# A change to a kernel

A Trainium2 kernel in raw Bass. Each change is traced through the code before it is run; then its result is given, and at the end why.

## The inputs

From the reference program:

~~~python
kernel_name = 'mk_flamingo_gated_d4_seqx_r8_2ff7d9'
~~~

The reference program's inputs, by name, type and shape:

~~~text
x: float32 [4, 512, 128]
ctx_1024: float32 [4, 154, 128]
mask_BxSxS2_bf0: bool [4, 512, 154]
g_xattn: float32 [4]
g_ffn: float32 [4]
L0_xattn_ln1_g: float32 [128]
L0_xattn_ln1_b: float32 [128]
L0_xattn_ln2_g: float32 [128]
L0_xattn_ln2_b: float32 [128]
L0_xattn_Wq: float32 [128, 1024]
L0_xattn_Wkv: float32 [128, 2048]
L0_xattn_Wo: float32 [1024, 128]
L0_ffn_gate_w: float32 [8, 128]
L0_ffn_gate_b: float32 [8]
L0_ffn_expert_bias: float32 [8]
L0_ffn_w1: float32 [8, 128, 512]
L0_ffn_b1: float32 [8, 512]
L0_ffn_w2: float32 [8, 512, 128]
L0_ffn_b2: float32 [8, 128]
L1_xattn_Wq: float32 [128, 128]
L1_xattn_bq: float32 [128]
L1_xattn_Wk: float32 [128, 128]
L1_xattn_bk: float32 [128]
L1_xattn_Wv: float32 [128, 128]
L1_xattn_bv: float32 [128]
L1_ffn_in_proj_w: float32 [384, 128]
L1_ffn_in_proj_b: float32 [384]
L1_ffn_out_w: float32 [128, 128]
L1_ffn_out_b: float32 [128]
L1_ffn_ln1_g: float32 [128]
L1_ffn_ln1_b: float32 [128]
L1_ffn_router_w: float32 [8, 128]
L1_ffn_router_b: float32 [8]
L1_ffn_w1: float32 [8, 128, 128]
L1_ffn_b1: float32 [8, 128]
L1_ffn_w2: float32 [8, 128, 128]
L1_ffn_b2: float32 [8, 128]
L1_ffn_ln2_g: float32 [128]
L1_ffn_ln2_b: float32 [128]
L2_xattn_Wq: float32 [128, 128]
L2_xattn_bq: float32 [128]
L2_xattn_Wk: float32 [128, 128]
L2_xattn_bk: float32 [128]
L2_xattn_Wv: float32 [128, 128]
L2_xattn_bv: float32 [128]
L2_xattn_Wo: float32 [128, 128]
L2_xattn_bo: float32 [128]
L2_ffn_w1_w: float32 [512, 128]
L2_ffn_w1_s: float32 [512]
L2_ffn_w2_w: float32 [512, 128]
L2_ffn_w2_s: float32 [512]
L2_ffn_h1_w: float32 [512, 512]
L2_ffn_h1_s: float32 [512]
L2_ffn_h2_w: float32 [512, 512]
L2_ffn_h2_s: float32 [512]
L2_ffn_w3_w: float32 [128, 512]
L2_ffn_w3_s: float32 [128]
L3_xattn_qkv_w: float32 [384, 128]
L3_xattn_qkv_b: float32 [384]
L3_xattn_sa_out_w: float32 [128, 128]
L3_xattn_sa_out_b: float32 [128]
L3_xattn_in_proj_w: float32 [384, 128]
L3_xattn_in_proj_b: float32 [384]
L3_xattn_mha_out_w: float32 [128, 128]
L3_xattn_mha_out_b: float32 [128]
L3_xattn_lin1_w: float32 [512, 128]
L3_xattn_lin1_b: float32 [512]
L3_xattn_lin2_w: float32 [128, 512]
L3_xattn_lin2_b: float32 [128]
L3_xattn_ln1_g: float32 [128]
L3_xattn_ln1_b: float32 [128]
L3_xattn_ln2_g: float32 [128]
L3_xattn_ln2_b: float32 [128]
L3_xattn_ln3_g: float32 [128]
L3_xattn_ln3_b: float32 [128]
L3_ffn_sim_matrix: float32 [128, 16]
L3_ffn_gates: float32 [16]
L3_ffn_q_proj: float32 [16, 128, 64]
L3_ffn_k_proj: float32 [16, 128, 64]
L3_ffn_v_proj: float32 [16, 128, 64]
L3_ffn_o_proj: float32 [16, 64, 128]
~~~

## The kernel

This version passes the check below. Parts that the changes do not touch are left out, as marked.

~~~python
from contextlib import ExitStack
import numpy as np
import concourse.bass as bass
from concourse import mybir
ALU = mybir.AluOpType
ACT = mybir.ActivationFunctionType
F32 = mybir.dt.float32
BF16 = mybir.dt.bfloat16
U8 = mybir.dt.uint8
I32 = mybir.dt.int32
U16 = mybir.dt.uint16
AX_X = mybir.AxisListType.X
P = 128
BATCH, SEQ, CTX = 4, 512, 154
TOKENS = BATCH * SEQ
TILES = TOKENS // P
QT = SEQ // P
# ... lines 18 to 26 left out
PAIRS = H0 // 2
# ... lines 28 to 43 left out
WEIGHTS = [
    {
# ... lines 46 to 48 left out
        "wo": (1024, lambda i: _kt(i["L0_xattn_Wo"])),
# ... lines 50 to 69 left out
    {
        "wq": (P, lambda i: i["L2_xattn_Wq"].T), "wk": (P, lambda i: i["L2_xattn_Wk"].T),
        "wv": (P, lambda i: i["L2_xattn_Wv"].T), "wo": (P, lambda i: i["L2_xattn_Wo"].T),
# ... lines 73 to 106 left out
    at, out = 0, {}
# ... lines 108 to 141 left out
    for part in range(3):
# ... lines 143 to 149 left out
SUBS = BATCH * PAIRS * 2 * QT
UNITS = SUBS // 4
GROUPS0 = BATCH * PAIRS
ONCE = {"similarity": "router_steps", "router_gate": "router_steps", "square": "router_steps", "squares": "router_steps",
        "bq_scaled": "filled", "bv_wide": "filled", "clear_shift": "filled", "context_rest": "filled", "ones": "filled",
        "clear": "filled", "tokens": "filled", "four_times": "filled", "wo_low": "filled", "mixed_low": "low_b", "summed": "router_steps", "ranked": "routed",
        "places": "placed", "tile_stats": "ve", "gathered": "low_b", "padded": "router_steps", "relative": "router_steps", "delta": "router_steps",
        "mix": "router_steps", "gates": "gate_steps", "gate_exp": "gate_steps"}
# ... lines 158 to 175 left out
class Kernel:
# ... lines 177 to 198 left out
    def mark(self, name, *key, n=1):
        of = self.family(name)
        self.count[of] = self.count.get(of, 0) + n
        self.times[name] = self.times.get(name, 0) + n
        key = key or (self.times[name],)
        assert self.counting != ((name, *key) in self.value_of), (name, key)
        self.value_of[(name, *key)] = self.count[of]
        return self.s[of]
    def at(self, name, *key):
        return self.s[self.family(name)], 1 if self.counting else self.value_of[(name, *key)]
# ... lines 209 to 211 left out
    def bank(self, pe, k, *event, n=1):
        old = {}
        for i in range(k, k + n):
            if i in self.freed:
                old[self.freed[i]] = True
            self.freed[i] = event
        for name, *key in old:
            pe.wait_ge(*self.at(name, *key))
        return self.psum[:, k * BANK:(k + n) * BANK]
    def bank_of(self, k, width=BANK):
        return self.psum[:, k * BANK:k * BANK + width]
# ... lines 223 to 243 left out
    def memory(self, const_widths, const_b_widths):
        nc, d = self.nc, self.dram
        self.psum = self.ctx.enter_context(nc.psum_tensor("banks", [P, 8 * BANK], F32))
# ... lines 247 to 255 left out
        self.gates = self.sb("gates", [P, 8])
# ... lines 257 to 274 left out
        for k, (slot, base) in enumerate([("a", 0), ("b", 0), ("c", 0), ("c", 386), ("c", 386 + 2576),
# ... lines 276 to 278 left out
            self.w.append({name: self.slots[slot][:, base + a:base + a + m] for name, (a, m) in at.items()})
            self.weight_plan.append((self.slots[slot][:, base:base + n], d[f"weights{k}"]))
# ... lines 281 to 289 left out
    def x_done(self, stage, b):
        return [("x0", QT * b + QT), ("x1", b), ("x2", b), ("x3", b), ("x4", 2 * b + 1), ("x5", b),
# ... lines 292 to 298 left out
        d, mark = self.dram, self.mark
# ... lines 300 to 315 left out
    def moments(self, ve, key, src, room, n=QT, r=P):
# ... lines 317 to 344 left out
    def scale(self, ve, key, src, dst, room, n=QT, r=P, gain=None, bias=None):
# ... lines 346 to 365 left out
    def turn(self, pe, key, src, bank, norm=None, rows=P):
# ... lines 367 to 372 left out
    def turned(self, ac, key, dst, bank, width=SEQ, scale=None, shift=None):
# ... lines 374 to 378 left out
    def follow_turn(self, pe, stage, b, bank=7):
        self.turn(pe, ("follow", stage, b), self.xn[:, self.rows_of(b), :], bank, ("follow", stage, b))
    def follow_turned(self, ac, stage, b, bank=7):
# ... lines 382 to 384 left out
    def products(self, pe, out, left, right, start, stop):
        for n, (a, b) in enumerate(((0, 0), (0, 1), (1, 0))):
            m = pe.matmul(out, left(a), right(b), start=start and n == 0, stop=stop and n == 2)
        return m
    def add_to_x(self, ve, t, psum, gate, row, factor=None, op=ALU.add):
        x, g, room = self.x[:, t, :], self.gates[:, gate:gate + 1], self.scratch[:, t % 4, :]
# ... lines 391 to 399 left out
        ve.wait_ge(*self.own("ve", ve.tensor_reduce(top, values, AX_X, ALU.max)))
        ve.wait_ge(*self.own("ve", ve.tensor_tensor(hot, values, top.unsqueeze(2).to_broadcast(wide), ALU.is_equal)))
        ve.wait_ge(*self.own("ve", ve.tensor_tensor(key, hot, places, ALU.mult)))
        ve.wait_ge(*self.own("ve", ve.tensor_reduce(best, key, AX_X, ALU.max)))
# ... lines 404 to 419 left out
    def image_memory(self):
# ... lines 421 to 431 left out
        self.inverse = [self.place(4) for _ in range(2)]
        self.spread = [self.place(2, 2, D0) for _ in range(2)]
        self.neg_max = [self.place(1) for _ in range(4)]
        self.mixed = self.place(PAIRS, SEQ)
        self.probs_parts = [t.rearrange("p h t n -> p (h t n)").bitcast(BF16).rearrange("p (h t n s) -> p h t n s", h=2, t=KT0 - 1, s=2)
                            for t in self.probs_t]
        self.weights_low = self.later[:, 0:1536].bitcast(BF16)
        self.x_parts = [self.later[:, a:a + SEQ].bitcast(BF16).rearrange("p (s n) -> p s n", s=2) for a in (1536, 1536 + SEQ)]
        wide = (BATCH - 1) * CTX + 2 * P
        self.ctxn_parts = self.later[:, 1536 + 2 * SEQ:1536 + 2 * SEQ + wide].bitcast(BF16).rearrange("p (s n) -> p s n", s=2)
        self.slot = [self.psum[:, 0:2 * BANK], self.psum[:, 2 * BANK:4 * BANK]]
        self.bank_a, self.bank_b = self.psum[:, 4 * BANK:5 * BANK], self.psum[:, 5 * BANK:6 * BANK]
        self.out_bank, self.side = self.psum[:, 6 * BANK:7 * BANK], self.psum[:, 7 * BANK:8 * BANK]
    def image_chores(self, i):
        out = []
        norm = lambda at, names: {**{at + t: (names[0], t) for t in range(QT)}, at + 4: (names[1], 0), at + 5: (names[2], 0),
                                  **{at + 6 + 2 * t: (names[3], t) for t in range(QT)}}
        for b in range(1, BATCH):
            steps = {**norm(0, ("once", "once_close", "once_power", "once_scale")), **norm(14, ("again", "again_close", "again_power", "again_scale")),
                     28: ("columns", 0), 29: ("x_low", 0)}
            first = (5, 37, 8 * PAIRS + 37)[b - 1]
            if i - first in steps:
                out.append((steps[i - first][0], b, steps[i - first][1]))
        for b in range(BATCH - 1):
            steps = {**norm(0, ("measure", "measure_close", "measure_power", "scale")), 14: ("follow", 0)}
            first = 8 * PAIRS * (b + 1) + 13
            if i - first in steps:
                out.append((steps[i - first][0], b, steps[i - first][1]))
        route = i - 8 * PAIRS * (BATCH - 1) - 30
        if route in (0, 3):
            out.append((("logits", None, None, "ranks")[route], 0, 0))
        elif route in range(5, 5 + 2 * ROUTED, 2):
            out.append(("send", (route - 5) // 2, 0))
# ... lines 465 to 473 stand in the diff
        return i // 4, i // 8, i // 8 // PAIRS, i // 8 % PAIRS, i % 4 // 2, i % 2
    def image_back(self, i):
        back, part = i // 4 - 2, i % 4
        return (back, part) if 0 <= back < UNITS and part in (0, 2) else (None, 0)
    def image_parts(self, n):
        w, p = self.w[0], n % PAIRS
        high = lambda name, at: w[name][:, at:at + P].bitcast(BF16).rearrange("p (n s) -> p n s", s=2)[:, :, 1]
        low = lambda at: self.weights_low[:, at:at + P]
        return ((high("wq", p * P), low(p * P)), (high("wkv", p * P), low(1024 + p * P)),
                (high("wkv", 1024 + p * P), low(2048 + p * P)), self.x_parts[n // PAIRS % 2])
    def in_room(self, b, k):
        return self.once_room[:, 2 * b + k, :]
    def image_pe(self, pe):
        w = self.w[0]
        pe.wait_ge(*self.at("dma_const", 16))
        self.turn(pe, ("in", 0), self.xn[:, 0:QT, :], 0, ("in", 0, 1))
        pe.wait_ge(*self.at("normed", "ctx", 0))
        self.turn(pe, ("ctxn", 0), self.ctxn[:, 0:QT, :], 1)
        self.turn(pe, ("ctxn", 1), self.ctxn[:, QT:QT + 1, :], 2, ("ctx", 1), CTX_LAST)
        self.turn(pe, ("ctx", 0), self.ctx_rows[:, 0:QT, :], 3)
        self.turn(pe, ("ctx", 1), self.ctx_rows[:, QT:QT + 1, :], 6, None, CTX_LAST)
        pe.wait_ge(*self.at("dma_weights0", 16))
        for part in range(4):
            self.image_project_pe(pe, 0, part)
        for i in self.image_steps():
            for what, b, _ in self.image_chores(i):
                if what == "columns":
                    self.turn(pe, ("in", b), self.xn[:, self.rows_of(b), :], 5, ("in", b, 1))
                elif what == "follow":
                    self.follow_turn(pe, 0, b, 5)
                elif what == "logits":
# ... lines 505 to 519 stand in the diff
            if back is not None:
                self.image_weigh_pe(pe, back, ((0, 1, 2), None, (3, 4))[part])
                if part == 2:
                    pe.wait_ge(*self.at("spread", back + 1))
                    for j in (0, 1):
# ... lines 525 to 530 stand in the diff
                self.image_project_pe(pe, i // 8 + 1, i % 8 // 2)
    def image_project_pe(self, pe, n, part):
        side, b = self.side, n // PAIRS
        queries, keys, values, x = self.image_parts(n)
        if part == 0:
            pe.wait_ge(*self.at("x_low0", b))
            pe.wait_ge(*self.at("weight_low", n % PAIRS // 4, 0))
            self.bank(pe, 7, "q_low", n + 1)
            m = self.products(pe, side, lambda s: queries[s], lambda s: x[:, s, :], True, True)
        elif part == 1:
            pe.wait_ge(*self.at("weight_low", n % PAIRS // 4, 1))
            self.bank(pe, 7, "k_low", 2 * n + 1)
            m = self.products(pe, side, lambda s: keys[s], lambda s: x[:, s, :], True, True)
        elif part == 2:
            self.bank(pe, 7, "v_low", 4 * n + 3)
            if n == 0:
                pe.wait_ge(*self.at("ctxn_low", 1))
                pe.wait_ge(*self.at("padded", 1))
            pe.wait_ge(*self.at("weight_low", n % PAIRS // 4, 2))
            c, c0 = self.ctxn_parts, b * CTX
            self.products(pe, side[:, 0:CTX], lambda s: keys[s], lambda s: c[:, s, c0:c0 + CTX], True, True)
            self.products(pe, side[:, 2 * P:3 * P], lambda s: c[:, s, c0:c0 + P], lambda s: values[s], True, True)
            if n % PAIRS == 0:
                pe.wait_ge(*self.at("four_times", b))
            for h in (0, 1):
                cols = slice(64 * h, 64 * h + 64)
                m = self.products(pe, side[:, 3 * P:4 * P][:, cols], lambda s: self.ctx_last[:, s, 32 * h:32 * h + P], lambda s: values[s][:, cols], True, True)
        else:
            self.bank(pe, 7, "v_low", 4 * n + 4)
            for t in range(QT):
                m = self.products(pe, side[:, t * P:(t + 1) * P], lambda s: x[:, s, t * P:(t + 1) * P], lambda s: values[s], True, True)
        m.then_inc(self.mark("projected"))
    def in_place(self, n, h):
        return self.at(f"dma_head{n % 2}{h}", 48 * (n // 2 + 1))
    def image_scores_pe(self, pe, i):
# ... lines 566 to 574 left out
        m.then_inc(self.mark("scores"))
# ... lines 576 to 591 left out
    def image_weigh_pe(self, pe, u, tiles):
        n = u // 2
        if tiles[0] == 0:
            pe.wait_ge(*self.at("low_a", 4 * u + 3))
            pe.wait_ge(*self.at("v_low", 4 * n + 4))
            self.bank(pe, 6, "mixed", u + 1)
# ... lines 598 to 600 left out
        orders = ((0, 1), (1, 1), (0, 0))
        for t in tiles:
            for which, (of_values, of_probs) in enumerate(orders):
                for h in (0, 1):
                    pe.matmul(self.out_bank[64 * h:64 * h + 64, 0:2 * P], self.v[n % 3][:, t, of_values, 64 * h:64 * h + 64],
                              self.probs_parts[u % 2][:, h, t, :, of_probs], start=t == 0 and which == 0, stop=False, skip_group_check=True)
        if tiles[-1] == KT0 - 2:
            rest = self.halves(self.rest_t[u % 2])
            for of_values, of_probs in orders:
                for j in (0, 1):
                    m = pe.matmul(self.out_bank[:, j * P:(j + 1) * P], self.v[n % 3][:, KT0 - 1 + j, of_values, :], rest[:, :, of_probs],
                                  start=False, stop=(of_values, of_probs) == orders[-1], skip_group_check=True)
            m.then_inc(self.mark("weighed"))
    def image_ve(self, ve):
        x, xn = self.x, self.xn
        for v in self.v:
            ve.memset(v[:, KT0 - 2:, :, :], 0.0)
        ve.memset(self.ctxn_parts[:, :, CTX_ROWS:], 0.0).then_inc(self.mark("padded"))
        ve.wait_ge(*self.at("dma_x0", 16))
        self.moments(ve, ("in", 0, 0), x[:, 0:QT, :], self.in_room(0, 0))
        self.scale(ve, ("in", 0, 0), x[:, 0:QT, :], xn[:, 0:QT, :], self.in_room(0, 0))
        ve.wait_ge(*self.at("normed", "in", 0, 0))
        self.moments(ve, ("in", 0, 1), xn[:, 0:QT, :], self.in_room(0, 1))
        self.scale(ve, ("in", 0, 1), xn[:, 0:QT, :], xn[:, 0:QT, :], self.in_room(0, 1))
        ve.wait_ge(*self.at("dma_ctx", 32))
        a, z = slice(0, QT), slice(QT, QT + 1)
        self.moments(ve, ("ctx", 0), self.ctx_rows[:, a, :], self.ctx_room[0])
        self.scale(ve, ("ctx", 0), self.ctx_rows[:, a, :], self.ctxn[:, a, :], self.ctx_room[0])
        self.moments(ve, ("ctx", 1), self.ctx_rows[:, z, :], self.ctx_room[1][:, 0:ROOM], 1, CTX_LAST)
        self.scale(ve, ("ctx", 1), self.ctx_rows[:, z, :], self.ctxn[:, z, :], self.ctx_room[1][:, 0:ROOM], 1, CTX_LAST)
        for part in range(4):
            self.image_lows_ve(ve, 0, part)
        for i in self.image_steps():
            for what, _, _ in self.image_chores(i):
                if what == "logits":
# ... lines 636 to 648 stand in the diff
                ve.wait_ge(*self.at("spread_kept", back + 1))
                ve.tensor_tensor(out, self.out_bank[:, 0:2 * P], out, ALU.mult).then_inc(self.mark("mixed"))
            if i < SUBS:
# ... lines 652 to 657 stand in the diff
            if 0 <= back < UNITS and i % 4 == 2:
                ve.wait_ge(*self.at("exp", 4 * back + 4))
                if back >= 2:
                    ve.wait_ge(*self.at("spread", back - 1))
                ve.reciprocal(self.inverse[back % 2], self.sums[back % 4]).then_inc(self.mark("inverted"))
            if 2 <= i < SUBS + 2:
                u, _, _, _, h, j = self.image_sub(i - 2)
                if u >= 2:
                    ve.wait_ge(*self.at("weighed", u - 1))
                ve.wait_ge(*self.at("turned_b", i - 1))
                ve.tensor_copy(self.probs_t[u % 2][:, h, 4, j * P:(j + 1) * P], self.bank_b[:, 0:P]).then_inc(self.mark("kept_b", i - 2))
            u = self.rest_due(i)
            if u is not None:
                whole = self.rest_t[u % 2]
                if u >= 2:
                    ve.wait_ge(*self.at("weighed", u - 1))
                ve.wait_ge(*self.at("turned_b", 4 * u + 6 if u < UNITS - 1 else SUBS + 1))
                ve.wait_ge(*self.own("ve", ve.tensor_copy(whole, self.bank_b[:, P:2 * P])))
                ve.tensor_tensor(self.halves(whole)[:, :, 0], self.bank_b[:, P:2 * P], self.halves(whole)[:, :, 1],
                                 ALU.subtract).then_inc(self.mark("low_c", u))
            for what, b, t in self.image_chores(i):
                rows = self.rows_of(b)
                if what == "once":
                    ve.wait_ge(*self.at(f"dma_x{b}", 16))
                    self.stats_of(ve, x[:, rows, :], self.in_room(b, 0), t)
                elif what == "once_close":
                    self.close_moments(ve, ("in", b, 0), self.in_room(b, 0))
                elif what == "once_scale":
                    self.scale_tile(ve, ("in", b, 0), x[:, rows, :], xn[:, rows, :], self.in_room(b, 0), t)
                elif what == "again":
                    ve.wait_ge(*self.at("normed", "in", b, 0))
                    self.stats_of(ve, xn[:, rows, :], self.in_room(b, 1), t)
                elif what == "again_close":
# ... lines 691 to 725 left out
    def image_ac(self, ac):
# ... lines 727 to 736 left out
        for part in range(4):
            self.image_keep_ac(ac, 0, part)
        for i in self.image_steps():
# ... lines 740 to 762 left out
            if back is not None and part == 2:
                out = self.mixed[:, back // 2 % PAIRS, back % 2 * 2 * P:(back % 2 + 1) * 2 * P]
                b = back // 2 // PAIRS
                if b >= 1:
                    ac.wait_ge(*self.at("brought", QT * (b - 1) + 2 * (back % 2) + 2))
                ac.wait_ge(*self.at("spread_turned", back + 1))
                ac.activation(out, self.out_bank[:, 2 * P:4 * P], ACT.Copy).then_inc(self.mark("spread_kept"))
            if i == 4:
                ac.wait_ge(*self.at("dma_rows", 16))
                ac.activation(self.gates[:, :], self.rows[:, 0:8], ACT.Tanh).then_inc(self.mark("gates"))
            if i // 8 + 1 < GROUPS0 and i % 8 in (0, 2, 4, 6):
                self.image_keep_ac(ac, i // 8 + 1, i % 8 // 2)
    def image_columns_ac(self, ac, b, bank):
        w = self.w[0]
        if b >= 2:
            ac.wait_ge(*self.at("projected", 4 * PAIRS * (b - 1)))
# ... lines 779 to 781 left out
    def image_keep_ac(self, ac, n, part):
        side = self.side
        ac.wait_ge(*self.at("projected", 4 * n + part + 1))
        if part == 0:
            if n >= 2:
                ac.wait_ge(*self.at("scores", 8 * n - 8))
            ac.activation(self.q[n % 2][:, 0, :], side, ACT.Copy, scale=D0 ** -0.5).then_inc(self.mark("q_high"))
        elif part in (1, 2):
# ... lines 790 to 802 left out
    def image_po(self, po):
# ... lines 804 to 834 left out
        for i in self.image_steps():
# ... lines 836 to 842 left out
            if i in (16, 24):
                whole = w["wo"][:, (i // 8 - 2) * BANK:(i // 8 - 1) * BANK]
                po.tensor_tensor(self.halves(whole)[:, :, 0], whole, self.halves(whole)[:, :, 1], ALU.subtract).then_inc(self.mark("wo_low"))
            back = i // 4 - 3
            if 0 <= back < UNITS and i % 4 == 0:
                whole = self.mixed[:, back // 2 % PAIRS, back % 2 * 2 * P:(back % 2 + 1) * 2 * P]
                po.wait_ge(*self.at("mixed", back + 1))
                po.tensor_tensor(self.halves(whole)[:, :, 0], whole, self.halves(whole)[:, :, 1], ALU.subtract).then_inc(self.mark("mixed_low"))
            if (i + 10) % (8 * PAIRS) == 0 and (i + 10) // (8 * PAIRS) < BATCH:
                self.four_times_po(po, (i + 10) // (8 * PAIRS))
# ... lines 853 to 882 left out
    def four_times_po(self, po, b):
        if b:
            po.wait_ge(*self.at("projected", 4 * (PAIRS * b - 1) + 3))
# ... lines 886 to 949 left out
        bank = self.bank(pe, k, "hot1", part)
# ... lines 951 to 961 left out
        ve.wait_ge(*self.own("ve", ve.tensor_tensor(logits, src, row["L0_ffn_gate_b"].unsqueeze(1).to_broadcast(wide), ALU.add)))
        ve.wait_ge(*self.own("ve", ve.tensor_tensor(logits, logits, row["L0_ffn_expert_bias"].unsqueeze(1).to_broadcast(wide), ALU.add)))
# ... lines 964 to 971 left out
        n, hot, before, ones = tiles.stop - tiles.start, self.hot1, self.cb["before"], self.cb["ones"]
# ... lines 973 to 975 left out
        bank = self.bank(pe, k, "placed1", part)
# ... lines 977 to 994 left out
        ve.wait_ge(*self.own("ve", ve.tensor_tensor(room, src, self.c["region"].unsqueeze(1).to_broadcast(wide), ALU.add)))
        ve.wait_ge(*self.own("ve", ve.tensor_tensor(room, room, self.hot1[:, tiles, :], ALU.mult)))
        ve.wait_ge(*self.own("ve", ve.tensor_reduce(self.number1[:, 0:n], room, AX_X, ALU.add)))
# ... lines 998 to 1035 left out
    def halves(self, words):
        return words.bitcast(BF16).rearrange("p (n s) -> p n s", s=2)
# ... lines 1038 to 1042 left out
    def experts_pe(self, pe):
# ... lines 1044 to 1053 left out
        def up(s):
            pe.wait_ge(*self.at("columns1_low", s))
            x = self.halves(self.columns1[s % 2])
            for f in range(FT):
                if f % 2 == 0:
                    bank = self.bank(pe, 2 + 2 * (s % 2) + f // 2, "relu1", s, f + 1)
                self.products(pe, bank[:, f % 2 * SORT:(f % 2 + 1) * SORT], lambda part: weights("w1", s, f, part),
                              lambda part: x[:, :, 1 - part], True, True).then_inc(self.mark("up1", s, f))
        def down(s):
            bank = self.bank(pe, 6, "shifted1", s)
            for f in range(FT):
                if f % 2 == 0:
                    pe.wait_ge(*self.at("relu1_low", s, f // 2))
                h = self.halves(self.hidden1[s % 2][:, f, :])
                m = self.products(pe, bank[:, 0:SORT], lambda part: weights("w2", s, f, part), lambda part: h[:, :, 1 - part], f == 0, f == FT - 1)
# ... lines 1069 to 1119 left out
    def experts_ve(self, ve):
# ... lines 1121 to 1126 left out
        for s in range(SORTED + 3):
            if s < SORTED:
                ve.wait_ge(*self.at("columns1", s))
                x = self.halves(self.columns1[s % 2])
                ve.tensor_tensor(x[:, :, 0], self.columns1[s % 2], x[:, :, 1], ALU.subtract).then_inc(self.mark("columns1_low", s))
            if 0 <= s - 1 < SORTED:
                o = s - 1
                for g in (0, 1):
                    ve.wait_ge(*self.at("relu1", o, 2 * g + 1))
                    whole = self.hidden1[o % 2][:, 2 * g:2 * g + 2, :].rearrange("p f n -> p (f n)")
                    h = self.halves(whole)
# ... lines 1138 to 1144 left out
        for b in range(BATCH):
            ve.wait_ge(*self.at(f"dma_x{b}", 32))
            rows = self.rows_of(b)
            ve.scalar_tensor_tensor(self.x[:, rows, :], self.added1[:, rows, :], self.gates[:, 4:5], self.x[:, rows, :], ALU.mult,
# ... lines 1149 to 1191 left out
    def onehead_pe(self, pe):
        w = self.w[2]
        parts = ((0, P), (1, CTX_REST))
        def weigh(b):
# ... lines 1196 to 1231 left out
        for b in range(BATCH):
# ... lines 1233 to 1241 left out
            if b > 0:
                weigh(b - 1)
            if b > 1:
                self.follow_turn(pe, 2, b - 2)
        weigh(BATCH - 1)
# ... lines 1247 to 1317 left out
    def onehead_po(self, po):
        self.follow_power(po, 1, BATCH - 1)
        po.wait_ge(*self.at("dma_weights7", 16))
        for name in ("qk", "v"):
            for c in range(self.w[7][name].shape[1] // BANK):
                whole = self.w[7][name][:, c * BANK:(c + 1) * BANK]
                po.tensor_tensor(self.halves(whole)[:, :, 0], whole, self.halves(whole)[:, :, 1], ALU.subtract).then_inc(self.mark("low7"))
# ... lines 1325 to 1342 left out
    def batch_loop(self):
        for k in range(BATCH * EXPERTS + 2):
            b, x = (k - 2) // EXPERTS, (k - 2) % EXPERTS
            closing = ({0: "measure", 1: "scale", 2: "measure_x", 3: "scale_x", 5: "turn"}.get(x), b - 1) if b > 0 else (None, 0)
            yield k if k < BATCH * EXPERTS else None, k - 2 if k >= 2 else None, closing
    def batch_pe(self, pe):
# ... lines 1349 to 1358 left out
        for b in range(BATCH):
            pe.wait_ge(*self.at("mixed3", b))
            self.turn(pe, ("mixed", b), self.mixed3[:, self.rows_of(b), :], b)
        for b in range(BATCH):
            pe.wait_ge(*self.at("columns", "mixed", b))
# ... lines 1364 to 1367 left out
        for b in range(BATCH):
            self.turn(pe, ("heads", b), y[:, self.rows_of(b), :], b, ("heads", b))
# ... lines 1370 to 1381 left out
        for up, down, (what, b) in self.batch_loop():
# ... lines 1383 to 1395 left out
            if what == "turn":
                self.follow_turn(pe, 3, b)
    def batch_ac(self, ac):
# ... lines 1399 to 1403 left out
        for b in range(BATCH):
            self.turned(ac, ("mixed", b), self.xt[:, self.cols_of(b)], b)
# ... lines 1406 to 1412 left out
        for up, down, (what, b) in self.batch_loop():
# ... lines 1414 to 1420 left out
            if what == "turn":
# ... lines 1422 to 1453 left out
        part = lambda n: qkv[:, :, n * P:(n + 1) * P]
# ... lines 1455 to 1466 left out
        ve.wait_ge(*self.own("ve", ve.tensor_reduce(most, by_key, AX_X, ALU.max)))
        ve.tensor_tensor(score, score, over(most), ALU.subtract).then_inc(self.mark("relative3"))
        ve.wait_ge(*self.at("exp3", 0))
        ve.wait_ge(*self.own("ve", ve.tensor_reduce(total, by_key, AX_X, ALU.add)))
        ve.wait_ge(*self.own("ve", ve.reciprocal(total, total)))
        ve.wait_ge(*self.own("ve", ve.tensor_tensor(score, score, over(total), ALU.mult)))
# ... lines 1473 to 1498 left out
        ve.wait_ge(*self.own("ve", ve.tensor_reduce(self.top3, probs, AX_X, ALU.max)))
        ve.tensor_tensor(probs, probs, per_token(self.top3), ALU.subtract).then_inc(self.mark("centred3"))
        ve.wait_ge(*self.at("exp3", 1))
        ve.wait_ge(*self.own("ve", ve.tensor_reduce(self.mass3, probs, AX_X, ALU.add)))
        ve.wait_ge(*self.own("ve", ve.reciprocal(self.mass3, self.mass3)))
        ve.wait_ge(*self.own("ve", ve.tensor_tensor(probs, probs, per_token(self.mass3), ALU.mult)))
        i = self.one_hot_of_max(ve, probs, self.c["down8"], self.top3, self.key3a, hot, key1)
        ve.wait_ge(*self.own("ve", i))
        ve.wait_ge(*self.own("ve", ve.scalar_tensor_tensor(probs, hot, -4.0, probs, ALU.mult, ALU.add)))
        i = self.one_hot_of_max(ve, probs, self.c["down8"], self.top3, self.key3b, self.hot3b, key2)
        ve.wait_ge(*self.own("ve", i))
        ve.wait_ge(*self.own("ve", ve.tensor_tensor(key1, key1, key2, ALU.min)))
# ... lines 1511 to 1517 left out
        for up, down, (what, b) in self.batch_loop():
# ... lines 1519 to 1528 left out
        for what in ("measure", "scale"):
# ... lines 1530 to 1533 left out
    def batch_close_ve(self, ve, what, b):
# ... lines 1535 to 1539 left out
        elif what == "scale":
# ... lines 1541 to 1543 left out
            ve.scalar_tensor_tensor(x, rows, self.gates[:, 5:6], x, ALU.mult, ALU.add).then_inc(self.mark("x3", b))
# ... lines 1545 to 1553 left out
        for up, down, (what, b) in self.batch_loop():
# ... lines 1555 to 1560 left out
    def context_memory(self, heads):
# ... lines 1562 to 1570 left out
        a.halves = [self.place(2, SEQ, dt=BF16) for _ in range(2)]
# ... lines 1572 to 1576 left out
        a.inverse, a.mixed = [self.place(HALF) for _ in range(2)], [self.place(HALF) for _ in range(2)]
# ... lines 1578 to 1584 left out
        if heads == 16:
            a.wq, a.wk, a.wv, a.wo = w["wq"], w["wk"], w["wv"], w["wo"]
            a.out_row = self.row["L2_xattn_bo"]
        else:
            a.wq, a.wk, a.wv = (w["in"][:, n * P:(n + 1) * P] for n in range(3))
            a.wo, a.out_row = w["mha_out"], self.row["L3_xattn_mha_out_b"]
# ... lines 1591 to 1593 left out
    def context_items(self, a):
        out, n = [], 2 * a.steps
        for u in range(2 * BATCH):
            b, h = u // 2, u % 2
            out += [(u + (i + 0.5) / n, "score", u, 2 * h + i // a.steps, i % a.steps) for i in range(n)]
            out.append((u + 0.999, "negate", u, 0, 0))
            if h == 0:
                out.append((u + 0.72, "values", b, 0, 0))
            elif b + 1 < BATCH:
                out.append((u + 0.12, "query", b + 1, 0, 0))
                out += [(u + 0.6 + 0.1 * g, "rows", b + 1, g, 7) for g in range(GROUPS)]
            out.append((u + 1.28, "lift", u, 0, 0))
            terms = []
            for c in range(a.chunks):
                terms += [("term", u, c, g) for g in range(GROUPS)]
                if c:
                    terms.append(("weigh", u, c - 1, 0))
            terms.append(("weigh", u, a.chunks - 1, 0))
            out += [(u + 1.38 + 0.88 * i / len(terms), *item) for i, item in enumerate(terms)]
            out += [(u + 2.27 + 0.1 * j, "divide", u, j, 0) for j in range(2)]
            out.append((u + 2.56, "finish", u, 0, 0))
        if a.stage == 4:
            out += [(1.2, "measure", 3, BATCH - 1, 0), (1.6, "scale", 3, BATCH - 1, 0), (2.2, "turn", 3, BATCH - 1, 0)]
            for b in range(BATCH - 1):
                out += [(2 * b + 3 + at, what, 4, b, 0) for at, what in ((0.65, "measure"), (0.88, "scale"), (1.1, "turn"))]
# ... lines 1619 to 1628 left out
    def context_spread(self, pe, out, halves, g, order):
        for r, part in enumerate(order):
            rows = out[WIDE * r:WIDE * (r + 1), :]
            if part is None:
                m = pe.matmul(rows, self.cb["eye_b"][0:WIDE, 2 * WIDE:3 * WIDE], halves[0:WIDE, 0, :], start=True, stop=True)
            else:
                m = pe.matmul(rows, self.cb["eye_b"][:, WIDE * g:WIDE * (g + 1)], halves[:, part, :], start=True, stop=True)
        return m
    def context_pe(self, pe, a, brought):
# ... lines 1638 to 1642 left out
        def rows(b, g, k):
            bank = self.bank(pe, k, "query_rows", s, b, g)
            pe.wait_ge(*self.at("query_low", s, b))
            self.context_spread(pe, bank, a.halves[b % 2], g, (0, 0, None, 1)).then_inc(self.mark("query_spread", s, b, g))
# ... lines 1647 to 1660 left out
        bank = self.bank(pe, 7, "out_bias", s)
        pe.wait_ge(*self.at("bv_wide", s))
        pe.matmul(bank[:, 0:P], a.bv_wide, a.wo, start=True, stop=True).then_inc(self.mark("bv_out", s))
        for what, u, c, g in self.context_items(a):
# ... lines 1665 to 1709 left out
            elif what == "weigh":
# ... lines 1711 to 1721 left out
            elif what == "finish":
                bank = self.bank(pe, 7, *brought(u))
                for j in (0, 1):
                    pe.wait_ge(*self.at("divided", s, u, j))
                    m = pe.matmul(bank[:, j * P:(j + 1) * P], a.mixed[u % 2][:, j * P:(j + 1) * P], a.wo, start=True, stop=True)
                m.then_inc(self.mark("brought", s, u))
            elif what == "turn":
                self.follow_turn(pe, u, c)
    def context_ac(self, ac, a):
        s = a.stage
        def query(b):
# ... lines 1733 to 1737 left out
            ac.activation(a.halves[b % 2][:, 0, :], self.bank_of(7), ACT.Identity, bias=a.bq_scaled,
# ... lines 1739 to 1754 left out
        for what, u, c, g in self.context_items(a):
# ... lines 1756 to 1771 left out
            elif what == "turn":
                self.follow_turned(ac, u, c)
    def context_ve(self, ve, a, finish):
# ... lines 1775 to 1786 left out
        for what, u, c, g in self.context_items(a):
# ... lines 1788 to 1806 left out
                ve.wait_ge(*self.own("ve", ve.tensor_copy(out[:, :, 0, :], most)))
                ve.tensor_tensor(out[:, :, 1, :], most, out[:, :, 0, :], ALU.subtract).then_inc(self.mark("shift", s, u))
            elif what == "divide":
                at = slice(c * P, (c + 1) * P)
                ve.wait_ge(*self.at("weighed", s, u, a.chunks - 1))
                if u >= 2:
                    ve.wait_ge(*self.at("brought", s, u - 2))
                ve.wait_ge(*self.own("ve", ve.reciprocal(a.inverse[u % 2][:, at], self.bank_of(5)[:, HALF + c * P:HALF + (c + 1) * P])))
                ve.tensor_tensor(a.mixed[u % 2][:, at], self.bank_of(5)[:, at], a.inverse[u % 2][:, at], ALU.mult).then_inc(self.mark("divided", s, u, c))
            elif what == "finish":
                ve.wait_ge(*self.at("brought", s, u))
# ... lines 1818 to 1837 left out
    def query_low(self, po, a, b):
        po.wait_ge(*self.at("query_high", a.stage, b))
        po.tensor_tensor(a.halves[b % 2][:, 1, :], a.exact[b % 2], a.halves[b % 2][:, 0, :],
# ... lines 1841 to 1871 left out
    def mask(self, b):
        halves = self.xn_words[:, 0:TILES * P].rearrange("p (b n) -> p b n", b=BATCH).bitcast(BF16)
        wide = QT * CTX
        return (halves[:, b, 0:wide].rearrange("p (t k) -> p t k", t=QT),
                halves[:, b, wide:wide + wide // 2].bitcast(U8).rearrange("p (t k) -> p t k", t=QT))
# ... lines 1877 to 1906 left out
    def masked_ve(self, ve):
        self.barrier(ve, 4)
        ve.wait_ge(*self.at("dma_weights4", 16))
        def finish(u):
# ... lines 1911 to 1917 left out
            ve.scalar_tensor_tensor(x, room, self.gates[:, 2:3], x, ALU.mult, ALU.add).then_inc(self.mark("x4", u))
# ... lines 1919 to 1940 left out
    def scaled_pe(self, pe):
# ... lines 1942 to 1944 left out
        for b in range(BATCH):
            pe.wait_ge(*self.at("xt_low5", b))
            for f in range(FT):
# ... lines 1948 to 1950 left out
                for side, name, event in ((0, "w1", "silu5"), (1, "w2", "gate5")):
                    bank = self.bank(pe, 2 * (n % 3) + side, event, n)
                    m = self.products(pe, bank, lambda part: w[name][:, 0, part, f * P:(f + 1) * P],
                                      lambda part: self.xt5[:, part, self.cols_of(b)], True, True)
                m.then_inc(self.mark("up5", n))
        bank = self.bank(pe, 7, "square5", 1)
# ... lines 1957 to 1960 left out
        for step, layer, b in self.scaled_layers():
            if layer < 2:
                src = self.gated5[:, b] if layer == 0 else self.hidden5[0][b % 2]
                pe.wait_ge(*(self.at("gate_low5", FT * b + FT - 1) if layer == 0 else self.at("hidden5", 0, b, FT - 1)))
                for o in range(FT):
                    bank = self.bank(pe, n % 4, "gelu5", layer, b, o)
                    n += 1
                    for i in range(FT):
                        m = self.products(pe, bank, lambda part: w[("h1", "h2")[layer]][:, i, part, o * P:(o + 1) * P],
                                          lambda part: src[:, part, i, :], i == 0, i == FT - 1)
                    m.then_inc(self.mark("layer5", layer, b, o))
            else:
# ... lines 1973 to 1975 left out
                for j in range(QT):
                    for i in range(FT):
                        m = self.products(pe, bank[:, j * P:(j + 1) * P], lambda part: h[:, part, i, j * P:(j + 1) * P],
# ... lines 1979 to 2013 left out
        ve.wait_ge(*self.own("ve", ve.tensor_copy(out[:, 0, :], src)))
# ... lines 2015 to 2040 left out
        ve.wait_ge(*self.own("ve", ve.tensor_scalar(self.square5, self.square5, 1e-12, None, ALU.max)))
# ... lines 2042 to 2044 left out
        ve.wait_ge(*self.own("ve", ve.tensor_scalar(self.gate, self.gate, 1.0, None, ALU.add)))
# ... lines 2046 to 2054 left out
                    ve.wait_ge(*self.own("ve", ve.tensor_copy(h[:, 0, o, :], self.whole5[n % 2])))
# ... lines 2056 to 2082 left out
    def decoder_pe(self, pe):
# ... lines 2084 to 2094 left out
        for b in range(BATCH):
            self.turn(pe, ("values", b), self.values6[:, self.rows_of(b), :], b)
# ... lines 2097 to 2103 left out
        for b in range(BATCH):
            self.turn(pe, ("first", b), y[:, self.rows_of(b), :], b, ("first", b))
        self.context_pe(pe, self.decoder, lambda u: ("taken6", u))
        for b in range(BATCH):
            self.turn(pe, ("second", b), y[:, self.rows_of(b), :], b, ("second", b))
# ... lines 2109 to 2134 left out
        for what in ("values", "first"):
# ... lines 2136 to 2152 left out
    def decoder_norm_ve(self, ve, which, b, gain=None):
# ... lines 2154 to 2158 left out
    def decoder_ve(self, ve):
# ... lines 2160 to 2175 left out
        ve.wait_ge(*self.own("ve", ve.tensor_tensor(delta, delta, score, ALU.mult)))
# ... lines 2177 to 2183 left out
            ve.wait_ge(*self.own("ve", ve.tensor_tensor(rows, rows, row["L3_xattn_sa_out_b"].unsqueeze(1).to_broadcast([P, QT, P]), ALU.add)))
# ... lines 2185 to 2200 left out
        for b in range(BATCH):
# ... lines 2202 to 2211 left out
            ve.wait_ge(*self.own("ve", ve.tensor_tensor(rows, rows, row["L3_xattn_lin2_b"].unsqueeze(1).to_broadcast([P, QT, P]), ALU.add)))
# ... lines 2213 to 2215 left out
            ve.scalar_tensor_tensor(x, rows, self.gates[:, 3:4], x, ALU.mult, ALU.add).then_inc(self.mark("x6", b))
# ... lines 2217 to 2221 left out
        room = lambda b: self.room[:, 2 * BATCH + b, :]
        self.follow_power(po, 5, BATCH - 1)
        for b in range(BATCH):
            self.power(po, ("first", b), room(b))
        po.wait_ge(*self.at("deviation", "first", BATCH - 1))
        self.context_po(po, self.decoder)
        for b in range(BATCH):
            self.power(po, ("second", b), room(b))
        for b in range(BATCH):
            if b == 0:
                po.memset(self.parts7[0:96, :], 0.0).then_inc(self.mark("clear7"))
            elif b == 2:
                self.router_root_po(po, 0)
            self.power(po, ("close", 6, b), room(b))
            if b < BATCH - 1:
                self.follow_power(po, 6, b)
    def mixture_memory(self):
        self.work_at = 0
        self.length7, self.junk7 = self.place(TILES), [self.place(P) for _ in range(2)]
        self.logits7, self.active7, self.rest7 = (self.place(TILES, E3) for _ in range(3))
        self.idle7, self.top7, self.best7, self.total7 = (self.place(TILES) for _ in range(4))
        self.key7, self.hot7a, self.hot7b = (self.place(TILES, E3) for _ in range(3))
        self.mix7_t = self.place(TOKENS)
        self.parts7 = self.place(TOKENS, dt=BF16)
        self.rest7_t = self.place(TOKENS)
        self.second7 = self.place(TOKENS, dt=BF16)
        self.scaled7 = [self.place(SEQ) for _ in range(6)]
        self.q7, self.k7 = ([self.place(SEQ) for _ in range(2)] for _ in range(2))
        self.half7, self.v7 = self.place(SEQ), [self.place(QT, P) for _ in range(2)]
        self.probs7, self.probs7_t = [self.place(SEQ) for _ in range(2)], [self.place(QT, P) for _ in range(2)]
        self.attended7 = [self.place(SEQ) for _ in range(2)]
        self.mixed7 = [self.place(SEQ) for _ in range(3)]
        self.col7 = [self.place(3) for _ in range(4)]
# ... lines 2255 to 2262 stand in the diff
        waiting = []
        for b in range(BATCH + 1):
            if b < BATCH:
                for x in range(E3):
                    yield b, x, waiting.pop(0) if waiting else []
            for now in waiting:
                yield b, None, now
            if b < BATCH:
                yield b, E3, []
                waiting = pieces(b)
    def mixture_bank(self, *event):
        self.small_at[event] = len(self.small_at) % 4
        return self.small_at[event]
    def mixture_pe(self, pe):
        w = self.w[7]
        spread1 = self.cb["spread1"].rearrange("p (e m) -> p e m", e=E3)
        spread2 = self.cb["spread2"].rearrange("p (e m) -> p e m", e=E3 // 2)
        self.barrier(pe, 7)
        pe.wait_ge(*self.at("low7", 6))
        def weights_of(selector, b, *event):
            bank = self.bank(pe, self.mixture_bank(*event), *event)
            return pe.matmul(bank, selector, self.parts7[0:96, self.cols_of(b)], start=True, stop=True)
        def products(b, x):
            both = (x, x + 1)
            words = {e: self.halves(self.scaled7[(E3 * b + e) % 6]) for e in both}
            if x == 0:
                self.bank(pe, 4, "projected7_k", b)
                self.bank(pe, 5, "projected7_v", b)
            for e in both:
                pe.wait_ge(*self.at("scaled7_low", E3 * b + e))
                of = self.halves(w["qk"][:, e * P:(e + 1) * P])
                self.products(pe, self.bank_of(4), lambda part: of[:, :, 1 - part], lambda part: words[e][:, :, 1 - part], e == 0, e == E3 - 1)
            for n, (of, at) in enumerate(((1, 1), (1, 0), (0, 1))):
                for e in both:
                    o = slice(64 * (e % 2), 64 * (e % 2) + 64)
                    m = pe.matmul(self.bank_of(5)[o, :], self.halves(w["v"][:, e * D3:(e + 1) * D3])[:, :, of], words[e][:, :, at],
                                  start=e < 2 and n == 0, stop=e >= E3 - 2 and n == 2)
            m.then_inc(self.mark("products7", E3 // 2 * b + x // 2))
        for b, x, pieces in self.mixture_steps():
            if x is not None and x < E3:
# ... lines 2303 to 2305 left out
                if x >= 3 and x % 2:
                    products(b, x - 3)
            elif x == E3:
                products(b, E3 - 2)
# ... lines 2310 to 2320 left out
            for what, o, t in pieces:
                q, k, n = self.q7[o % 2], self.k7[o % 2], (t + 1) * P
                tile = QT * o + t
                if what == "scores":
# ... lines 2325 to 2329 left out
                elif what == "turn":
# ... lines 2331 to 2335 left out
                elif what == "weigh":
# ... lines 2337 to 2360 left out
        bank = self.bank(pe, k, "logits7", b)
# ... lines 2362 to 2368 left out
        bank = self.bank(pe, k, "small_columns", 7, b)
# ... lines 2370 to 2390 left out
    def mixture_ac(self, ac):
        y = self.xn
        self.barrier(ac, 7)
        for b, x, pieces in self.mixture_steps():
# ... lines 2395 to 2411 left out
            for what, o, t in pieces:
                tile, n = QT * o + t, (t + 1) * P
                if what == "scores":
# ... lines 2415 to 2420 left out
                elif what == "turn":
# ... lines 2422 to 2426 left out
                elif what == "weigh" and t == QT - 1:
# ... lines 2428 to 2489 left out
    def mixture_ve(self, ve):
        self.barrier(ve, 7)
        for b, x, pieces in self.mixture_steps():
            for what, o, t in pieces:
                if what == "turn":
# ... lines 2495 to 2520 left out
            for what, o, t in pieces:
                tile, n = QT * o + t, (t + 1) * P
                c = self.col7[tile % 4]
                if what == "scores":
                    ve.wait_ge(*self.at("scores7", tile))
                    ve.wait_ge(*self.own("ve", ve.tensor_reduce(c[:, 0:1], self.bank_of(self.small_at["exp7", tile], n), AX_X, ALU.max, negate=True)))
# ... lines 2527 to 2535 left out
                elif what == "bring" and t == E3 // 2 - 1:
                    ve.wait_ge(*self.at("brought7", E3 // 2 * o + t))
                    for j in range(QT):
                        x = self.x[:, QT * o + j, :]
                        i = ve.scalar_tensor_tensor(x, self.bank_of(7)[:, j * P:(j + 1) * P], self.gates[:, 7:8], x, ALU.mult, ALU.add)
                    i.then_inc(self.mark("x7", o))
    def mixture_po(self, po):
        self.barrier(po, 7)
        for n in range(BATCH * E3):
# ... lines 2545 to 2550 left out
            po.tensor_tensor(self.halves(z)[:, :, 0], z, self.halves(z)[:, :, 1], ALU.subtract).then_inc(self.mark("scaled7_low", n))
# ... lines 2552 to 2646 left out
~~~

## The check

Each version is built for the chip and then run in the instruction-level simulator with its race detector on. The run must end, and the outputs must be finite and agree with the reference within bounds. A version can fail by a data race, a semaphore race, a deadlock, NaN or inf, wrong values, a read of memory that it has not written, or a refusal by the build. The simulator fills memory that was never written with NaN and refuses most reads of bytes that still belong to an earlier tile.

## Change 1, to the kernel above

~~~diff
--- before.py
+++ after.py
@@ -465,9 +465,7 @@
         return out
     def image_late(self, i):
         b, late = i // (8 * PAIRS) - 1, i % (8 * PAIRS)
-        return (b, (6, 7, 10, 11).index(late)) if b >= 0 and late in (6, 7, 10, 11) else None
-    def late_bank(self, b, t):
-        return 5 if b < BATCH - 1 else (7, 4)[t % 2]
+        return (b, (6, 10).index(late) * 2) if b >= 0 and late in (6, 10) else None
     def image_steps(self):
         return range(SUBS + 15)
     def image_sub(self, i):
@@ -505,15 +503,6 @@
                     self.route_logits_pe(pe, 0, 5)
                 elif what == "ranks":
                     self.route_ranks_pe(pe, 0, 5)
-            if self.image_late(i):
-                b, t = self.image_late(i)
-                pe.wait_ge(*self.at("mixed_low", 2 * PAIRS * (b + 1) - int(t < 2)))
-                pe.wait_ge(*self.at("wo_low", 2))
-                bank = self.bank(pe, self.late_bank(b, t), "x0", QT * b + t + 1)
-                for p in range(PAIRS):
-                    of, by = self.halves(self.mixed[:, p, t * P:(t + 1) * P]), self.halves(w["wo"][:, p * P:(p + 1) * P])
-                    m = self.products(pe, bank[:, 0:P], lambda part: of[:, :, 1 - part], lambda part: by[:, :, 1 - part], p == 0, p == PAIRS - 1)
-                m.then_inc(self.mark("brought"))
             if i < SUBS:
                 self.image_scores_pe(pe, i)
             back, part = self.image_back(i)
@@ -525,6 +514,17 @@
                         t = pe.transpose(self.out_bank[:, (2 + j) * P:(3 + j) * P],
                                          self.spread[back % 2][:, j, :, :].rearrange("p h d -> p (h d)"), self.eye)
                     t.then_inc(self.mark("spread_turned"))
+            if self.image_late(i):
+                b, t = self.image_late(i)
+                pe.wait_ge(*self.at("mixed_low", 2 * PAIRS * (b + 1) - int(t < 2)))
+                pe.wait_ge(*self.at("wo_low", 2))
+                bank = self.bank(pe, 5, "x0", QT * b + t + 2)
+                for j in (t, t + 1):
+                    for p in range(PAIRS):
+                        of, by = self.halves(self.mixed[:, p, j * P:(j + 1) * P]), self.halves(w["wo"][:, p * P:(p + 1) * P])
+                        m = self.products(pe, bank[:, (j - t) * P:(j - t + 1) * P], lambda part: of[:, :, 1 - part], lambda part: by[:, :, 1 - part],
+                                          p == 0, p == PAIRS - 1)
+                    m.then_inc(self.mark("brought"))
             if 2 <= i < SUBS + 2 or self.rest_due(i) is not None:
                 self.image_turn_pe(pe, i - 2)
             if i // 8 + 1 < GROUPS0 and i % 8 in (0, 2, 4, 6):
@@ -636,13 +636,6 @@
                     self.route_hot_ve(ve, 0, 5)
                 elif what == "ranks":
                     self.route_places_ve(ve, 0, 5)
-            if self.image_late(i):
-                b, t = self.image_late(i)
-                if (b, t) == (0, 0):
-                    ve.wait_ge(*self.at("gates", 1))
-                ve.wait_ge(*self.at("brought", QT * b + t + 1))
-                tile = self.x[:, QT * b + t, :]
-                ve.scalar_tensor_tensor(tile, self.bank_of(self.late_bank(b, t), P), self.gates[:, 0:1], tile, ALU.mult, ALU.add).then_inc(self.mark("x0"))
             back = i // 4 - 2
             if 0 <= back < UNITS and i % 4 == 3:
                 out = self.mixed[:, back // 2 % PAIRS, back % 2 * 2 * P:(back % 2 + 1) * 2 * P]
@@ -652,6 +645,14 @@
                 u = i // 4
                 ve.wait_ge(*self.at("scores", i + 1))
                 ve.tensor_reduce(self.neg_max[i % 4], self.slot[i % 2][:, 0:KEYS0], AX_X, ALU.max, negate=True).then_inc(self.mark("max"))
+            if self.image_late(i):
+                b, t = self.image_late(i)
+                if (b, t) == (0, 0):
+                    ve.wait_ge(*self.at("gates", 1))
+                ve.wait_ge(*self.at("brought", QT * b + t + 2))
+                for j in (t, t + 1):
+                    tile = self.x[:, QT * b + j, :]
+                    ve.scalar_tensor_tensor(tile, self.bank_b[:, (j - t) * P:(j - t + 1) * P], self.gates[:, 0:1], tile, ALU.mult, ALU.add).then_inc(self.mark("x0"))
             if i >= 1 and (i - 1) // 8 + 1 < GROUPS0 and (i - 1) % 8 in (0, 2, 4, 6):
                 self.image_lows_ve(ve, (i - 1) // 8 + 1, (i - 1) % 8 // 2)
             back = i // 4 - 1
@@ -2255,8 +2256,8 @@
     def mixture_steps(self):
         def pieces(b):
             out = []
-            for i in range(QT + 2):
-                out.append([(what, b, t) for what, t in (("turn", i - 1), ("scores", i), ("weigh", i - 2)) if 0 <= t < QT])
+            for i in range(QT + 3):
+                out.append([(what, b, t) for what, t in (("turn", i - 2), ("scores", i), ("weigh", i - 3)) if 0 <= t < QT])
             for p in range(E3 // 2 + 1):
                 out.append([(what, b, n) for what, n in (("scale", p), ("bring", p - 1)) if 0 <= n < E3 // 2])
             return out
~~~

### Trace

1. Hunks in order.
 - `image_late`: now fires at `late in (6, 10)` with t = 0 or 2. `late_bank` is removed.
 - `image_pe`: the late block leaves its place before the scores and goes after the weigh and spread transposes. It writes bank 5 columns 0:2P for two tiles, with two `brought` marks and freeing event `("x0", QT*b+t+2)`.
 - `image_ve`: the late block moves after the `max` reduce. It waits for `brought` QT*b+t+2, reads two halves of `bank_b`, writes two `x` tiles and marks `x0` twice.
 - `mixture_steps`: QT+3 slots, turn at lag 2, weigh at lag 3. It touches `probs7`, `probs7_t`, `col7` and the small banks 0 to 3.

2. Sizes. `wo` is 1024 wide in blocks of P, so PAIRS = 8, 8*PAIRS = 64, SUBS = 4*8*2*4 = 256 and UNITS = 64. Steps run to 270. Late steps are 70, 74, 134, 138, 198, 202, 262 and 266. `(6, 10).index(late) * 2` gives 0 and 2.

3. Is the left operand ready? At t = 0, b = 0, PE waits for `mixed_low` 15, which is unit 14, the last pair's first half (columns 0:2P, tiles 0 and 1). VE multiplies unit 14 at step 4*16+3 = 67 and GpSimd splits it at step 68. At t = 2 the wait is 16: VE step 71, GpSimd step 72, PE step 74. For b = 3 the waits are 63 (VE 259, GpSimd 260, PE 262) and 64 (263, 264, 266). `int(t < 2)` covers both j of each call.

4. Is `mixed` overwritten early? The Scalar copy for unit 16 (half 0) is at step 74 and waits for `brought` 2. Unit 17 (half 1), at step 78, waits for `brought` 4. PE reaches count 2 at step 70 and 4 at step 74. Each count now stands for both tiles of its half, so this guard fits.

5. Counts. Each j issues its own `m.then_inc(self.mark("brought"))`, giving 4b+t+1 and 4b+t+2. VE waits for 4b+t+2, so it reads bank 5 only after both products, and no PE write to that bank overlaps. `x0` is marked inside the j loop as well, so the bank event exists as key 2, 4, ..., 16. The last is 4*3+2+2 = 16.

6. Does the second `start=True` harm the first tile? The Trainium skill's PSUM page says that `first_mm` clears the written bits of the whole bank in the quadrants written, not the data. Tile t has finished its eight pairs, with stop on the last, before tile t+1 starts. Nothing is added to columns 0:P afterwards, so the sum stands. The bank holds 2P = 256 of its 512 columns.

7. Does the wider write hit live data in columns P:2P? `low_c` reads `bank_b[:, P:2P]` after `turned_b` 4u+6, the turn of sub 4u+5, made at step 4u+7. For the last unit the wait is SUBS+1 = 257, one extra turn beyond the 256 subs, which agrees with the condition `or self.rest_due(i) is not None`. These counts indicate one rest transpose at a step of residue 3. The body of `image_turn_pe` and of `rest_due` is left out. Late steps have residue 2. VE executes `low_c` of step 67 before `kept_b` of step 69, and the late call's `self.bank(pe, 5, ...)` takes the preceding bank event before step 70 writes. So a `kept_b` wait also covers the older rest read.

8. The last batch formerly used banks 7 and 4, now 5. At step 262 the sub turns ended at 257 and the extra rest turn falls at 259. The weigh of unit 63 at step 262 stands before the late block and consumes that rest. Its exact waits are left out, but its operand `rest_t` is what `low_c` produces. At 266 the bank event is `x0` 14. Other users of bank 5: columns at 33, 65 and 129, follow at 91, 155 and 219, logits at 222, ranks at 225. None shares a late step.

9. Can the new order deadlock? On PE at step 70 the sequence is scores, weigh and spread transpose, late, `image_turn_pe(68)`. The later bank-5 turn must await `x0`. VE at step 70 first needs `scores` 71, issued by PE before the late block, then `brought` 2. Its wait on `turned_b` 69 comes after `x0`. The `spread` PE needs is for unit 15; its reciprocal ran at VE step 66, not after the late block of step 70. GpSimd needs `mixed` 15 from VE step 67. No edge returns to the blocked step. At 266 there are no scores, and `mixed` 64 was VE step 263, so the chain is open there too.

10. VE operands. `scalar_tensor_tensor` has one PSUM tensor, an SBUF gate and an SBUF tile, which is legal. The two tiles are distinct. `gates` is still awaited at (0, 0), from Scalar step 4. The follow measurement of batch 0 starts at step 77, after both writes, now at step 74 at the latest. `x0` totals 16 as before, so `x_done` keys resolve.

11. `mixture_steps` length. Six `low7` marks give E3*(128+64)/512 = 6, so E3 = 16. The list is now 7+9 = 16 slots, formerly 15. `waiting.pop(0)` empties it exactly over x = 0 to 15. The last bring is at x = 15; for the final batch the list drains with x = None. Weigh 3 is in slot 6 and scale 0 in slot 7, so order is kept. `q7`, `k7` and `v7` alternate by batch and are not rewritten before the next batch's close.

12. `probs7` has two rooms. Slot 2 now holds turn 0 and scores 2, if rooms go by tile parity. Does exp 2 overwrite probabilities before PE turns tile 0? Turn precedes scores in every slot, both in PE's and Scalar's loops. VE's turn work is in a loop before its scores work. An explicit wait in the exp is left out, but a Scalar evacuation of turn 0 would still precede exp 2. `probs7_t`: turn t at t+2, weigh at t+3, turn t+2 at t+4; the old distance is kept. `col7` has four rooms: tile t is used to slot t+3 at most, before t+4.

13. Small banks rotate by four in PE's issue order. With one weights bank per x (lines left out), turn and scores in a slot, the fourth earlier allocation lies in a preceding slot for all three kinds. `bank` waits for its consumer, which needs nothing from the present slot. This closes on that assumed count.

14. The forecast is a pass. The riskiest new access is the two-tile write over `bank_b` columns P:2P. It closes by `bank = self.bank(pe, 5, "x0", QT * b + t + 2)`, with VE reading the rest before the later kept tile. What remains open is the left-out waits of `image_turn_pe` and of the mixture's exp.

Verdict before the run: it passes the check (chance of passing: 84 in 100).

### Result

The version passed the check.

## Why change 1 passed

A near version failed with a data race:

~~~text
PsumBankConflict: PSUM bank conflict (core 0): DVE READ(banks) and the earlier PE WRITE(banks) both use PSUM bank 5, partitions 0-31, and nothing orders them: the earlier instruction is PE instruction #1604 and engine DVE is only synchronized with PE instructions through #1582.
Prior Instruction I-2154 :  PE Matmult out=[dt.float32@banks_set+2688:[[4096, 128], [1, 128]]] in=[dt.bfloat16@weights_a_set+7945:[[8232, 128], [2, 128]], dt.bfloat16@work_set+42761:[[43600, 128], [2, 128]]] start_tensor_calc=False stop_tensor_calc=False tile_size=(128, 128) tile_position=(0, 0) 
[cut]
~~~

From that version to this one:

~~~diff
--- before.py
+++ after.py
@@ -650,6 +650,6 @@
                 if (b, t) == (0, 0):
                     ve.wait_ge(*self.at("gates", 1))
+                ve.wait_ge(*self.at("brought", QT * b + t + 2))
                 for j in (t, t + 1):
-                    ve.wait_ge(*self.at("brought", QT * b + j + 1))
                     tile = self.x[:, QT * b + j, :]
                     ve.scalar_tensor_tensor(tile, self.bank_b[:, (j - t) * P:(j - t + 1) * P], self.gates[:, 0:1], tile, ALU.mult, ALU.add).then_inc(self.mark("x0"))
~~~

The risky place is the pair of tiles now sharing bank 5. PE writes tile t to columns 0:P and tile t+1 to P:2P, marking `brought` after each. VE then reads both halves. Different columns do not separate the engines. The Trainium skill's PSUM page forbids TensorE and VectorE from using one bank and quadrant at once, and the message applies the same rule.

The line that holds is `ve.wait_ge(*self.at("brought", QT * b + t + 2))`, placed before the j loop. The first pair gives count 2, so VE reads nothing until both tiles' 2 × 24 matmuls are complete.

The near version waited inside the loop for `QT * b + j + 1`, which lets the first read start after tile t alone. Its message fits this. The write at `banks_set+2688` is 5*512 + 128, columns P:2P of bank 5. DVE was synchronized through PE #1582, while #1604 is 22 instructions later, inside a tile of 24 products. The DVE instruction is not printed, so that it is the read of columns 0:P is likely.

In the other direction, `self.bank(pe, 5, "x0", QT * b + t + 2)` records the second `x0`, so PE's next bank-5 write waits for both reads. The second tile's `start=True` clears written bits, not the first tile's finished data (PSUM page).

The trace in hindsight. Step 5 decided it: VE "reads bank 5 only after both products", with counts 4b+t+1 and 4b+t+2. That is the line the near version lacked. Step 14 put the main risk on earlier readers of columns P:2P instead of on this overlap.

Steps 7 and 8 rested on the left-out `image_turn_pe` and `rest_due`. Step 12 rested on the unseen wait in the mixture's exp, and step 13 on an assumed one weights bank per x. The pass settles these doubts for the simulator only: no race, deadlock or wrong value arose from the bank-5 reuse or the longer turn lag. A run on the chip is not run.

To carry over. When two tiles are packed into the same quadrants of one PSUM bank and PE writes both without waiting for the reader in between, check that the reader's first wait counts the last matmul of the pair, not only that of the tile it reads, and that the bank's release event covers the reader's last read.
